# A change to a kernel

A Trainium2 kernel in raw Bass. Each change is traced through the code before it is run; then its result is given, and at the end why.

## The inputs

The reference program's inputs, by name, type and shape:

~~~text
x: float32 [32, 64, 512]
ctx_4096: float32 [32, 64, 512]
fside_Bx32xSxS2_0: float32 [32, 32, 64, 64]
mask_BxSxS2_bk0: bool [32, 64, 64]
g_xattn: float32 [1]
g_ffn: float32 [1]
L0_xattn_Wq: float32 [512, 4096]
L0_xattn_Wk: float32 [512, 4096]
L0_xattn_Wv: float32 [512, 4096]
L0_xattn_Wo: float32 [4096, 512]
L0_ffn_c1_w: float32 [16, 512]
L0_ffn_c2_w: float32 [1792, 16]
L0_ffn_w1: float32 [1792, 512]
L0_ffn_w2t: float32 [1792, 512]
~~~

## The kernel

This version passes the check below. Parts that the changes do not touch are left out, as marked.

~~~python
from contextlib import ExitStack
import numpy as np
import concourse.bass as bass
from concourse import mybir
F32 = mybir.dt.float32
F32R = mybir.dt.float32r
BF16 = mybir.dt.bfloat16
U8 = mybir.dt.uint8
ALU = mybir.AluOpType
ACT = mybir.ActivationFunctionType
AX = mybir.AxisListType
B, S, D, H, DH = 32, 64, 512, 32, 128
INTER, SPARSITY, RANK = 1792, 32, 16
P = 128
PAIRS = B * S // P
HALVES = 2
PPH = PAIRS // HALVES
HTOK = PPH * P
HPG = 2
GROUPS = H // HPG
GC = HPG * DH
ITERS = HALVES * GROUPS
CH = D // P
TB = 512
NTB = HTOK // TB
OUTS = 12
HUS = 2 * OUTS // PPH
PIECE = 1024
RAW = 3
XR = 3
SCALE = float(np.float32(1.0) / np.sqrt(np.float32(DH)))
EPS = 1e-5
MASKED = -1e37
IC = INTER // P
NBLK = INTER // SPARSITY
IB = [(0, 512), (512, 512), (1024, 512), (1536, 256)]
TGRP = [(0, 4), (4, 4), (8, 4), (12, 2)]
X2R = 5
FU = 256
SLOTS = ITERS * PPH
FIRST_SLOT = -PPH
POOL_CONSTS = 4 + SPARSITY
def pieces():
    start = [("wk", 0, PIECE)] + [("ctx", c, PIECE) for c in range(CH)] + [("wv", 0, PIECE)]
    out = [(*q, FIRST_SLOT - 1, "act", "dve") for q in start]
    for s in range(FIRST_SLOT, SLOTS):
        it, i = divmod(s, PPH)
        for at, kind, nxt in ((1, "wq", 1), (4, "wo", 1), (3, "wk", 2), (6, "wv", 2)):
            if i == at and it + nxt < ITERS:
                out.append((kind, it + nxt, PIECE, s, "dve", "pool"))
        if s in (xn_base(1) - 2, xn_base(1) - 1):
            c = CH + 2 * (s - xn_base(1) + 2)
            out += [("ctx", c, PIECE, s, "dve", "dve"), ("ctx", c + 1, PIECE, s, "dve", "dve")]
        if it == ITERS - 1 and i == 0:
            out += [("c1", 0, CH * P, s, "act", "pool"), ("c2", 0, PIECE, s, "act", "dve"),
                    ("c2", 1, INTER - PIECE, s, "act", "dve")]
        if it == ITERS - 1 and 1 <= i < 5:
            out += [("w1", n, PIECE, s, "act", "dve" if n in (1, 4) else "pool")
                    for n in range(2 * i - 2, min(2 * i, 7))]
    out += [("w2", n, PIECE, SLOTS + 3, "act", "pool" if n % 2 else "dve") for n in range(7)]
    return out
def ffn_uses():
    turn = [0, 0]
    def two(base, i, use):
        turn[i] += 1
        return (use, base + (turn[i] - 1) % 2)
    out = [two(0, 0, ("x", 0)), two(0, 0, ("x", 1)), two(0, 0, ("t", 0))]
    out += [two(0, 0, ("sel", 0, k)) for k in range(4)]
    out += [two(0, 0, ("h", 0, k)) for k in range(4)]
    for j in range(PAIRS):
        if j == 0:
            out += [two(4, 1, ("x", 2)), two(4, 1, ("x", 3))]
        for k in range(4):
            if j == 0:
                out.append((("sel", 1, k), 2 + k % 2))
            if j and k == 0:
                out.append((("out", j - 1), 6))
            out.append(two(4, 1, ("ht", j, k)))
            if j and j % 2 == 0 and j + 3 < PAIRS and k == 1:
                out += [two(4, 1, ("x", j + 2)), two(4, 1, ("x", j + 3))]
        if j % 2 == 0 and j + 3 < PAIRS:
            out.append((("t", j // 2 + 1), 7))
        for k in range(4):
            if j + 1 < PAIRS:
                out.append((("h", j + 1, k), k % 2))
            if j + 2 < PAIRS:
                out.append((("sel", j + 2, k), 2 + k % 2))
    out.append((("out", PAIRS - 1), 6))
    return out
def xn_base(half):
    return PPH * (GROUPS * half - 1)
def x_tiles():
    out = []
    for s in range(FIRST_SLOT - 1, SLOTS + 3):
        for half in range(HALVES):
# ... lines 96 to 99 left out
            if 0 <= p < PPH:
                out.append(("res", PPH * half + p, s))
        if s == SLOTS - PPH - 1:
            out += [("ffn", 0, s), ("ffn", 1, s)]
    return out
def psw_uses():
    out = []
    for s in range(FIRST_SLOT, SLOTS + 2):
        if 0 <= s - 2 < SLOTS:
            out.append(("wo", s - 2))
        for half in range(HALVES):
            j = s - xn_base(half)
            if 0 <= j < 4:
                out += [("xn", PPH * half + 2 * j), ("xn", PPH * half + 2 * j + 1)]
    return out
def build(nc, x, ctx_t, bias, mask, gates, wq, wk, wv, wo, c1, c2, w1, w2, out):
    PIECES = pieces()
    piece_no = {(q[0], q[1]): n for n, q in enumerate(PIECES)}
    F_USES = ffn_uses()
# ... lines 119 to 122 left out
        f_before[use] = last_in.get(b)
        last_in[b] = use
    XT = x_tiles()
    xt_no = {(k, t): n for n, (k, t, _) in enumerate(XT)}
    PSW = psw_uses()
    psw_no = {u: n for n, u in enumerate(PSW)}
    n_psw = len(PSW)
    LN_TILES = PAIRS
    x1_dram = nc.dram_tensor("x1_between_halves", [PAIRS, P, D], F32, kind="Internal").ap()
    with ExitStack() as whole:
        def sb(stack, name, shape, dt):
            return stack.enter_context(nc.sbuf_tensor(name, shape, dt))
        def sem(name):
            return whole.enter_context(nc.semaphore(name))
        bank = [whole.enter_context(nc.psum_tensor(f"bank{i}", [P, 512], F32)) for i in range(8)]
        ident = sb(whole, "ident", [P, P], F32)
        raw = [sb(whole, f"raw{i}", [P, PIECE], F32) for i in range(RAW)]
        gate_in = sb(whole, "gate_in", [P, 2], F32)
        gate = sb(whole, "gate_tanh", [P, 2], F32)
        stats = [sb(whole, f"ln_stats{i}", [P, 6], F32) for i in range(2)]
        mv = [sb(whole, f"ln_mean_var{i}", [P, 2], F32) for i in range(2)]
        veps = [sb(whole, f"ln_var_eps{i}", [P, 1], F32) for i in range(2)]
        rstd = [sb(whole, f"ln_rstd{i}", [P, 1], F32) for i in range(2)]
        minus_half = sb(whole, "minus_half", [P, 1], F32)
        xn = [sb(whole, f"xn{i}", [P, D], F32) for i in range(2)]
        rank_w = sb(whole, "earlier_is_larger", [P, SPARSITY], BF16)
        with ExitStack() as st:
            xnt = [sb(st, f"xnt_{n}", [P, CH, HTOK], F32R) for n in ("hi", "lo")]
            ctxt = [sb(st, f"ctxt_{n}", [P, CH, HTOK], F32R) for n in ("hi", "lo")]
            wkvq = {k: [sb(st, f"{k}_{n}", [P, CH, GC], F32R) for n in ("hi", "lo")]
                    for k in ("wk", "wv", "wq")}
            kt, v, bias_in = [None] * 2, [None] * 2, [None] * 2
            def per_iteration(i):
                kt[i] = sb(st, f"kt{i}", [P, HPG, HTOK], F32)
                if i:
                    qt[0] = sb(st, "qt", [P, HPG, HTOK], F32)
                v[i] = sb(st, f"v{i}", [P, PPH, GC], F32)
                bias_in[i] = sb(st, f"bias_in{i}", [P, PPH, HPG * S], F32)
            qt = [None]
            per_iteration(0)
            per_iteration(1)
            qt = qt[0]
            wo_s = [[sb(st, f"wo{i}_{n}", [P, HPG, D], F32R) for n in ("hi", "lo")] for i in range(2)]
            cxo = [[sb(st, f"attn_t{i}_{n}", [P, HPG, P], F32R) for n in ("hi", "lo")] for i in range(2)]
            mask_in = sb(st, "mask_in", [P, PAIRS, S], U8)
            mask_add = sb(st, "mask_add", [P, PAIRS, S], BF16)
            valid = sb(st, "row_has_key", [P, PAIRS], F32)
            bm = [sb(st, f"bias_mask{i}", [P, HPG, S], F32) for i in range(2)]
            sc = [sb(st, f"scores{i}", [P, HPG, S], F32) for i in range(2)]
            ex = [sb(st, f"exp{i}", [P, HPG, S], F32) for i in range(2)]
            negmax = [sb(st, f"negmax{i}", [P, HPG], F32) for i in range(2)]
# ... lines 174 to 179 left out
        with ExitStack() as st:
            w1s = [sb(st, f"w1_{n}", [P, CH * INTER], F32R) for n in ("hi", "lo")]
            c1s = [sb(st, f"c1_{n}", [P, CH, P], F32R) for n in ("hi", "lo")]
            c2s = sb(st, "c2_stacked", [P, INTER], F32R)
            xft, ts, x2 = [None] * 2, [None] * 2, [None] * X2R
            def per_unit(i):
                xft[i] = [sb(st, f"xft{i}_{n}", [P, CH, FU], F32R) for n in ("hi", "lo")]
                ts[i] = sb(st, f"low_rank_stacked{i}", [P, FU], F32R)
                x2[2 * i:2 * i + 2] = [sb(st, f"x1_tile{n}", [P, D], F32) for n in (2 * i, 2 * i + 1)]
            per_unit(0)
            pick = sb(st, "selector", [P, INTER], F32)
            is_max = sb(st, "is_max", [P, NBLK, SPARSITY], BF16)
            first = [sb(st, f"first_max{i}", [P, NBLK, SPARSITY], BF16) for i in range(2)]
            m1 = sb(st, "block_max", [P, NBLK], F32)
            m2 = sb(st, "block_first", [P, NBLK], BF16)
            hm = sb(st, "h_picked", [P, INTER], F32)
            per_unit(1)
            x2[4] = sb(st, "x1_tile4", [P, D], F32)
            hmt = [sb(st, f"h_picked_t_{n}", [P, IC, P], F32R) for n in ("hi", "lo")]
            w2s = sb(st, "w2_hi_lo_by_piece", [P, 7, 2, PIECE], F32R)
        raw_in = [sem(f"dma_raw{i}") for i in range(RAW)]
        bias_sem = [sem(f"dma_bias{i}") for i in range(2)]
# ... lines 202 to 218 left out
        dve_hi = sem("dve_hi")
        dve_lo = sem("dve_lo")
        act_hi = sem("act_hi")
        dve_s = sem("dve_s")
# ... lines 223 to 230 left out
        dve_mask = sem("dve_mask")
        pool_c = sem("pool_const")
        pool_own = sem("pool_own")
        pool_bm = sem("pool_bm")
# ... lines 235 to 246 left out
        dve_t = sem("dve_ffn_t")
# ... lines 248 to 254 left out
        def wait(eng, s, n):
            if n > 0:
                eng.wait_ge(s, n)
        def ring(eng, sems, n):
            eng.wait_ge(sems[n % len(sems)], 16 * (n // len(sems) + 1))
# ... lines 260 to 275 left out
        def source(kind, i):
            if kind == "ctx":
                return ctx_t[i // CH, i % CH]
            if kind in ("wk", "wv", "wq", "wo"):
                return {"wk": wk, "wv": wv, "wq": wq, "wo": wo}[kind][i % GROUPS]
            if kind == "c1":
                return c1
            t = {"w1": w1, "w2": w2, "c2": c2}[kind]
            return t[:, i * PIECE:min((i + 1) * PIECE, t.shape[1])]
# ... lines 285 to 300 left out
        def pieces_to(n, column):
            return sum(q[column] == PIECES[n][column] for q in PIECES[:n + 1])
        def wait_hi(eng, n):
            wait(eng, hi_sem[PIECES[n][4]], pieces_to(n, 4))
        def wait_split(eng, n):
            wait(eng, lo_sem[PIECES[n][5]], pieces_to(n, 5))
        def wait_bank_free(eng, use):
            b = f_before[use]
            if b is None:
                bk = f_bank[use]
                wait(eng, (act_proj, act_proj, dve_s, dve_s, act_pt, dve_clo, dve_psw, dve_psw)[bk],
                     (OUTS * ITERS, OUTS * ITERS, SLOTS, SLOTS, SLOTS, SLOTS, n_psw, n_psw)[bk])
            elif b[0] in ("x", "t", "out"):
                wait(eng, {"x": dve_fx, "t": dve_t, "out": dve_o}[b[0]], b[1] + 1)
            else:
                wait(eng, {"sel": act_i, "h": dve_hm, "ht": dve_hl}[b[0]], 4 * b[1] + b[2] + 1)
        def wait_early_free(eng):
            wait(eng, pe_proj, OUTS * ITERS)
            wait(eng, pe_score, PPH * (ITERS - 1))
            wait(eng, pe_pv, PPH * (ITERS - 1))
            wait(eng, pool_bm, PPH * (ITERS - 1))
        def wait_k_q_free(eng):
            wait(eng, pe_score, SLOTS)
        def wait_late_free(eng):
            wait(eng, pe_psw, n_psw)
            wait(eng, dve_acc, PAIRS)
        @block.sync
        def _(sp):
            todo = []
            def add(slot, order, f):
                todo.append((slot, order, len(todo), f))
            def load_piece(n):
                kind, i, cols = PIECES[n][:3]
                if n >= RAW:
                    wait_split(sp, n - RAW)
                sp.dma_start(raw[n % RAW][:, 0:cols], source(kind, i)).then_inc(raw_in[n % RAW], 16)
            def load_x(n):
                kind, t, _ = XT[n]
                if n >= XR:
                    k0, t0, _ = XT[n - XR]
                    if k0 in ("ln", "ffn"):
                        wait(sp, dve_xn, t0 + 1 + (LN_TILES if k0 == "ffn" else 0))
                    else:
                        wait(sp, dve_acc, t0 + 1)
                if kind == "ffn":
                    sp.wait_ge(x1_out[t], 16)
                sp.dma_start(xt[n % XR][:, :], (x1_dram if kind == "ffn" else x)[t])\
                    .then_inc(xt_in[n % XR], 16)
            def load_bias(it):
                wait(sp, pool_bm, PPH * (it - 1))
                sp.dma_start(bias_in[it % 2][:, :, :], bias[it]).then_inc(bias_sem[it % 2], 16)
            def store_x1(t):
                wait(sp, dve_acc, t + 1)
                sp.dma_start(x1_dram[t], acc[:, t % PPH, :]).then_inc(x1_out[t % PPH], 16)
            def load_x2(t):
                if t >= X2R:
                    sp.wait_ge(out_sem[t % X2R], 16 * (t // X2R))
                elif t < 2:
                    wait_early_free(sp)
                elif t == 2:
                    wait_k_q_free(sp)
                sp.wait_ge(x1_out[t % PPH], 16 * (t // PPH + 1))
                sp.dma_start(x2[t % X2R][:, :], x1_dram[t]).then_inc(x2_in[t % X2R], 16)
            for t in range(2):
                add(PPH * (ITERS - 1), -1, lambda t=t: load_x2(t))
            for t in range(2, X2R):
                add(SLOTS, -1, lambda t=t: load_x2(t))
            add(-97, 0, lambda: sp.dma_start(mask_in[:, :, :], mask).then_inc(mask_sem, 16))
            for n in range(len(PIECES)):
                add(PIECES[n - RAW][3] if n >= RAW else -99, 0, lambda n=n: load_piece(n))
            for n in range(len(XT)):
                add(XT[n - XR][2] if n >= XR else -98, 1, lambda n=n: load_x(n))
            for it in range(ITERS):
                add(PPH * (it - 1), 2, lambda it=it: load_bias(it))
            for t in range(PAIRS):
                it = GROUPS * (t // PPH + 1) - 1
                add(PPH * it + t % PPH + 4, -2, lambda t=t: store_x1(t))
            todo.sort(key=lambda a: a[:3])
            for item in todo[:2 * RAW]:
                item[3]()
            sp.dma_start(gate_in[:, :], gates).then_inc(gate_sem, 16)
            for item in todo[2 * RAW:]:
                item[3]()
            for t in range(PAIRS):
                wait(sp, dve_o, t + 1)
                sp.dma_start(out[t], x2[t % X2R][:, :]).then_inc(out_sem[t % X2R], 16)
                if t + X2R < PAIRS:
                    load_x2(t + X2R)
            for k in range(X2R):
                sp.wait_ge(out_sem[k], 16 * len(range(k, PAIRS, X2R)))
            for k in range(PPH):
                sp.wait_ge(x1_out[k], 16 * HALVES)
        @block.gpsimd
        def _(pool):
            pool.memset(ident[:, :], 0.0).then_inc(pool_own, 1)
            for i in range(2):
                pool.memset(pb[i][:, :, :], 0.0).then_inc(pool_c, 1)
            pool.memset(minus_half[:, :], -0.5).then_inc(pool_c, 1)
            for t in range(SPARSITY):
                pool.memset(rank_w[:, t:t + 1], float(SPARSITY - t)).then_inc(pool_c, 1)
            wait(pool, pool_own, 1)
            pool.affine_select(out=ident[:, :], in_=ident[:, :], compare_op=ALU.not_equal, fill=1.0,
                               base=0, pattern=[[-1, P]], channel_multiplier=1).then_inc(pool_c, 1)
            own = [1]
            def do_rstd(n):
                wait(pool, dve_stat, n + 1)
                wait(pool, dve_xn, n - 1)
                pool.tensor_scalar(veps[n % 2][:, :], mv[n % 2][:, 1:2], EPS, None, ALU.add)\
                    .then_inc(pool_own, 1)
                own[0] += 1
                wait(pool, pool_own, own[0])
                pool.tensor_tensor(rstd[n % 2][:, :], veps[n % 2][:, :], minus_half[:, :], ALU.pow)\
                    .then_inc(pool_rstd, 1)
            def do_bm(s):
                it, p = divmod(s, PPH)
                if s == 0:
                    wait(pool, dve_mask, 2)
                if p == 0:
                    ring(pool, bias_sem, it)
                wait(pool, dve_s, s - 1)
                tile = PPH * (it // GROUPS) + p
                pool.tensor_tensor(
                    bm[s % 2][:, :, :], bias_in[it % 2][:, p, :].rearrange("p (h k) -> p h k", h=HPG),
                    mask_add[:, tile, :].unsqueeze(1).broadcast_to([P, HPG, S]), ALU.add)\
                    .then_inc(pool_bm, 1)
            def do_lo(n):
                kind, i, cols = PIECES[n][:3]
                hi, lo = dest(kind, i)
                wait_hi(pool, n)
                pool.tensor_tensor(lo, raw[n % RAW][:, 0:cols], hi.bitcast(F32), ALU.subtract)\
                    .then_inc(pool_lo, 1)
            def rank(t):
                wait(pool, dve_e, t + 1)
                pool.tensor_tensor(is_max[:, :, :], is_max[:, :, :],
                                   rank_w[:, :].unsqueeze(1).broadcast_to([P, NBLK, SPARSITY]), ALU.mult)\
                    .then_inc(pool_e, 1)
            n = 0
            for s in range(FIRST_SLOT - 1, SLOTS + 4):
                for k, t, slot in XT:
                    if k == "ln" and slot == s:
                        do_rstd(t)
                if s == SLOTS - PPH - 1:
# ... lines 443 to 451 left out
                if s == SLOTS + 3:
                    rank(1)
                while n < len(PIECES) and PIECES[n][3] == s:
                    if PIECES[n][5] == "pool":
                        do_lo(n)
                    n += 1
            for j in range(PAIRS):
                if j % 2 and j + 4 < PAIRS:
                    do_rstd(LN_TILES + j + 3)
                    do_rstd(LN_TILES + j + 4)
# ... lines 462 to 464 left out
        def _(act):
            n = [0]
            def his(s):
                while n[0] < len(PIECES) and PIECES[n[0]][3] == s:
                    kind, i, cols, _, by, _ = PIECES[n[0]]
                    if by == "act":
                        wait_dest_free(act, kind, i)
                        ring(act, raw_in, n[0])
                        act.activation(dest(kind, i)[0], raw[n[0] % RAW][:, 0:cols], ACT.Copy)\
                            .then_inc(act_hi, 1)
                    n[0] += 1
# ... lines 476 to 478 left out
            def evac(n):
# ... lines 480 to 486 left out
                elif k < 8:
                    j = k - 4
                    wait(act, pe_pv, PPH * (it - 1))
                    o = v[it % 2][:, 2 * j:2 * j + 2, :].rearrange("p a b -> p (a b)")
                else:
                    tb, h = divmod(k - 8, HPG)
                    wait(act, pe_score, PPH * (it - 1) + (tb + 1) * (TB // P))
                    o = qt[:, h, tb * TB:(tb + 1) * TB]
                act.activation(o, b, ACT.Copy).then_inc(act_proj, 1)
            def exps(s):
                wait(act, dve_max, s + 1)
                wait(act, dve_p, s - 1)
                for h in range(HPG):
                    last = act.activation(ex[s % 2][:, h, :], sc[s % 2][:, h, :], ACT.Exp,
                                          bias=negmax[s % 2][:, h:h + 1], scale=1.0,
                                          accum_out=rsum[s % 2][:, h:h + 1])
                last.then_inc(act_exp, 1)
            def probs_t(s):
                wait(act, pe_pt, s + 1)
                wait(act, pe_pv, s - 1)
                act.activation(pt[s % 2][:, :, :].rearrange("p a b -> p (a b)"), bank[4][:, 0:HPG * P],
                               ACT.Copy).then_inc(act_pt, 1)
            def chi(s):
                wait(act, pe_pv, s + 1)
                if s >= 2:
                    wait(act, pe_psw, psw_no[("wo", s - 2)] + 1)
                act.activation(cxo[s % 2][0][:, :, :].rearrange("p a b -> p (a b)"),
                               bank[5][:, 0:HPG * P], ACT.Copy).then_inc(act_chi, 1)
            def xhi(t):
                n = psw_no[("xn", t)]
                wait(act, pe_psw, n + 1)
                if t >= PPH:
                    wait(act, pe_proj, OUTS * GROUPS)
                p = t % PPH
                act.activation(xnt[0][:, :, p * P:(p + 1) * P],
                               bank[6 + n % 2][:, :].rearrange("p (c t) -> p c t", c=CH),
                               ACT.Copy).then_inc(act_xhi, 1)
            def fx_hi(t):
                wait(act, pe_x, t + 1)
                wait(act, pe_h, 4 * (2 * (t // 2) - 2))
                u, a = divmod(t, 2)
                act.activation(xft[u % 2][0][:, :, a * P:(a + 1) * P],
                               bank[f_bank[("x", t)]][:, :].rearrange("p (c t) -> p c t", c=CH),
                               ACT.Copy).then_inc(act_fx, 1)
            def sel(t, k):
                wait(act, dve_e, t)
                a, w = IB[k]
                wait(act, pe_i, 4 * t + k + 1)
                act.activation(pick[:, a:a + w], bank[f_bank[("sel", t, k)]][:, 0:w], ACT.Copy)\
                    .then_inc(act_i, 1)
            def ht_hi(t, k):
                a, w = TGRP[k]
                wait(act, pe_ht, 4 * t + k + 1)
                if t:
                    wait(act, pe_ou, 4 * (t - 1) + k + 1)
                act.activation(hmt[0][:, a:a + w, :].rearrange("p a b -> p (a b)"),
                               bank[f_bank[("ht", t, k)]][:, 0:w * P], ACT.Copy).then_inc(act_h, 1)
            for s in range(FIRST_SLOT, SLOTS + 2):
                it, i = divmod(s, PPH)
                done = [None] * HUS
                if it + 1 < ITERS:
                    done = [OUTS * (it + 1) + (HUS * i + u) // 2 if (HUS * i + u) % 2 else None
                            for u in range(HUS)]
                for half in range(HALVES):
# ... lines 551 to 579 left out
            fx_hi(3)
            wait_late_free(act)
            for j in range(PAIRS):
                for k in range(4):
                    if j == 0:
                        sel(1, k)
                    ht_hi(j, k)
                    if j and j % 2 == 0 and j + 3 < PAIRS and k == 1:
                        fx_hi(j + 2)
                        fx_hi(j + 3)
                if j == 0:
                    his(SLOTS + 3)
                for k in range(4):
                    if j + 2 < PAIRS:
                        sel(j + 2, k)
        @block.vector
        def _(dve):
            step = [0]
            def link(ins):
                step[0] += 1
                ins.then_inc(dve_step, 1)
                return step[0]
            def after(n):
                dve.wait_ge(dve_step, n)
            def masks():
                dve.wait_ge(mask_sem, 16)
                dve.tensor_scalar(mask_add[:, :, :], mask_in[:, :, :], -MASKED, MASKED, ALU.mult, ALU.add)\
                    .then_inc(dve_mask, 1)
                dve.tensor_reduce(valid[:, :], mask_in[:, :, :], AX.X, ALU.max).then_inc(dve_mask, 1)
            def split(n):
                kind, i, cols, _, by_hi, by_lo = PIECES[n]
                hi, lo = dest(kind, i)
                r = raw[n % RAW][:, 0:cols]
                if by_hi == "dve":
                    wait_dest_free(dve, kind, i)
                    ring(dve, raw_in, n)
                    dve.tensor_copy(hi, r).then_inc(dve_hi, 1)
                if by_lo == "dve":
                    wait_hi(dve, n)
                    if kind != "c2":
                        dve.tensor_tensor(lo, r, hi.bitcast(F32), ALU.subtract).then_inc(dve_lo, 1)
                        return
                    rows = slice(0, 64)
                    dve.tensor_tensor(lo[rows], r[rows], hi[rows].bitcast(F32), ALU.subtract)\
                        .then_inc(dve_lo, 1)
            def ln_stats(n, src):
                wait(dve, dve_xn, n - 1)
                wait(dve, pool_rstd, n - 1)
                a = link(dve.bn_stats(stats[n % 2][:, :], src))
                after(a)
                dve.bn_aggr(mv[n % 2][:, :], stats[n % 2][:, :]).then_inc(dve_stat, 1)
            def ln_norm(n, src, transposed, k):
                wait(dve, pool_rstd, n + 1)
                wait(dve, transposed, k)
                dve.tensor_scalar(xn[n % 2][:, :], src, mv[n % 2][:, 0:1], rstd[n % 2][:, :],
                                  ALU.subtract, ALU.mult).then_inc(dve_xn, 1)
            def scores(s):
                wait(dve, pe_score, s + 1)
                wait(dve, pool_bm, s + 1)
                wait(dve, act_exp, s - 1)
                dve.scalar_tensor_tensor(out=sc[s % 2][:, :, :],
                                         in0=bank[2 + s % 2][:, 0:HPG * S].rearrange("p (h k) -> p h k", h=HPG),
                                         scalar=SCALE, in1=bm[s % 2][:, :, :],
                                         op0=ALU.mult, op1=ALU.add).then_inc(dve_s, 1)
                wait(dve, dve_s, s + 1)
                dve.tensor_reduce(negmax[s % 2][:, :], sc[s % 2][:, :, :], AX.X, ALU.max, negate=True)\
                    .then_inc(dve_max, 1)
            def probs(s):
                tile = PPH * (s // PPH // GROUPS) + s % PPH
                wait(dve, act_exp, s + 1)
                a = link(dve.reciprocal(rinv[s % 2][:, :], rsum[s % 2][:, :]))
                after(a)
                wait(dve, pe_pt, s - 1)
                for q in range(2):
                    r = slice(q * S, (q + 1) * S)
                    last = dve.scalar_tensor_tensor(
                        out=pb[s % 2][r, :, q * S:(q + 1) * S], in0=ex[s % 2][r, :, :],
                        scalar=valid[r, tile:tile + 1],
                        in1=rinv[s % 2][r, :].unsqueeze(2).broadcast_to([S, HPG, S]),
                        op0=ALU.mult, op1=ALU.mult)
                last.then_inc(dve_p, 1)
            def clo(s):
                wait(dve, act_chi, s + 1)
                hi, lo = (t[:, :, :].rearrange("p a b -> p (a b)") for t in cxo[s % 2])
                dve.tensor_tensor(lo, bank[5][:, 0:HPG * P], hi.bitcast(F32), ALU.subtract)\
                    .then_inc(dve_clo, 1)
            def add_wo(s):
# ... lines 667 to 671 left out
                if it % GROUPS == 0:
# ... lines 673 to 675 left out
                    return
                dve.tensor_tensor(acc[:, p, :], acc[:, p, :], b, ALU.add).then_inc(dve_psw, 1)
                if it % GROUPS == GROUPS - 1:
                    m = xt_no[("res", tile)]
                    ring(dve, xt_in, m)
                    wait(dve, dve_psw, n + 1)
                    dve.scalar_tensor_tensor(out=acc[:, p, :], in0=acc[:, p, :], scalar=gate[:, 0:1],
                                             in1=xt[m % XR][:, :], op0=ALU.mult, op1=ALU.add)\
                        .then_inc(dve_acc, 1)
            def xlo(t):
                n = psw_no[("xn", t)]
                p = t % PPH
                wait(dve, act_xhi, t + 1)
                dve.tensor_tensor(xnt[1][:, :, p * P:(p + 1) * P],
                                  bank[6 + n % 2][:, :].rearrange("p (c t) -> p c t", c=CH),
                                  xnt[0][:, :, p * P:(p + 1) * P].bitcast(F32), ALU.subtract)\
                    .then_inc(dve_psw, 1)
            L = LN_TILES
            def f_ln(ts_):
                for t in ts_:
                    if t >= 2:
                        ring(dve, x2_in, t)
                        ln_stats(L + t, x2[t % X2R][:, :])
                    else:
                        ring(dve, xt_in, xt_no[("ffn", t)])
                        ln_stats(L + t, xt[xt_no[("ffn", t)] % XR][:, :])
                for t in ts_:
                    if t >= 2:
                        ln_norm(L + t, x2[t % X2R][:, :], pe_x, t - 1)
                    else:
                        ln_norm(L + t, xt[xt_no[("ffn", t)] % XR][:, :],
                                pe_psw, psw_no[("xn", PAIRS - 2 + t)] + 1)
            def fx_lo(t):
                u, a = divmod(t, 2)
                wait(dve, act_fx, t + 1)
                dve.tensor_tensor(xft[u % 2][1][:, :, a * P:(a + 1) * P],
                                  bank[f_bank[("x", t)]][:, :].rearrange("p (c t) -> p c t", c=CH),
                                  xft[u % 2][0][:, :, a * P:(a + 1) * P].bitcast(F32), ALU.subtract)\
                    .then_inc(dve_fx, 1)
            def low_rank(u):
                wait(dve, pe_t, u + 1)
                wait(dve, pe_i, 4 * 2 * (u - 1))
                b = bank[f_bank[("t", u)]]
                a = link(dve.tensor_copy(ts[u % 2][:, :], b[:, 0:FU]))
                after(a)
                for q in (32, 96):
                    last = dve.tensor_tensor(ts[u % 2][q:q + 32, :], b[q:q + 32, 0:FU],
                                             ts[u % 2][q:q + 32, :].bitcast(F32), ALU.subtract)
                last.then_inc(dve_t, 1)
            blk = pick[:, :].rearrange("p (n k) -> p n k", k=SPARSITY)
            mx_done = [0]
            def block_max(t, k):
                a, w = IB[k]
                wait(dve, act_i, 4 * t + k + 1)
                mx_done[0] = link(dve.tensor_reduce(
                    m1[:, a // SPARSITY:(a + w) // SPARSITY],
                    blk[:, a // SPARSITY:(a + w) // SPARSITY, :], AX.X, ALU.max))
            def mark_max(t):
                after(mx_done[0])
                wait(dve, dve_oh, t)
                dve.tensor_tensor(is_max[:, :, :], blk, m1[:, :].unsqueeze(2).broadcast_to([P, NBLK, SPARSITY]),
                                  ALU.is_equal).then_inc(dve_e, 1)
            def block_rank(t):
                wait(dve, pool_e, t + 1)
                mx_done[0] = link(dve.tensor_reduce(m2[:, :], is_max[:, :, :], AX.X, ALU.max))
            def first_max(t):
                after(mx_done[0])
                wait(dve, dve_hm, 4 * (t - 1))
                dve.tensor_tensor(first[t % 2][:, :, :], is_max[:, :, :],
                                  m2[:, :].unsqueeze(2).broadcast_to([P, NBLK, SPARSITY]),
                                  ALU.is_equal).then_inc(dve_oh, 1)
            def pick_h(t, k):
                a, w = IB[k]
                wait(dve, pe_h, 4 * t + k + 1)
                wait(dve, dve_oh, t + 1)
                wait(dve, pe_ht, 4 * (t - 1) + 4)
                dve.scalar_tensor_tensor(
                    out=hm[:, a:a + w], in0=bank[f_bank[("h", t, k)]][:, 0:w], scalar=0.0,
                    in1=first[t % 2][:, :, :].rearrange("p a b -> p (a b)")[:, a:a + w],
                    op0=ALU.max, op1=ALU.mult).then_inc(dve_hm, 1)
            def ht_lo(t, k):
                a, w = TGRP[k]
                wait(dve, act_h, 4 * t + k + 1)
                hi, lo = (x[:, a:a + w, :].rearrange("p a b -> p (a b)") for x in hmt)
                dve.tensor_tensor(lo, bank[f_bank[("ht", t, k)]][:, 0:w * P], hi.bitcast(F32), ALU.subtract)\
                    .then_inc(dve_hl, 1)
            def finish(t):
                wait(dve, pe_ou, 4 * t + 4)
                if t < 2:
                    ring(dve, x2_in, t)
                dve.scalar_tensor_tensor(out=x2[t % X2R][:, :], in0=bank[6][:, :], scalar=gate[:, 1:2],
                                         in1=x2[t % X2R][:, :], op0=ALU.mult, op1=ALU.add)\
                    .then_inc(dve_o, 1)
            n = 0
            for s in range(FIRST_SLOT - 1, SLOTS + 4):
# ... lines 771 to 776 left out
                    xlo(before[0] + 1)
                if 0 <= s < SLOTS:
                    scores(s)
                if s == FIRST_SLOT:
                    wait(dve, pool_c, POOL_CONSTS)
                    wait(dve, act_gate, 1)
                early = s - (SLOTS - PPH)
                if early == 7:
                    pick_h(0, 0)
                    pick_h(0, 1)
                if early in (9, 10):
                    pick_h(0, early - 7)
                if 0 <= s - 3 < SLOTS and not before:
                    add_wo(s - 3)
                ln = [(t, xt_no[("ln", t)]) for k, t, slot in XT if k == "ln" and slot == s]
                for t, m in ln:
                    ring(dve, xt_in, m)
                    ln_stats(t, xt[m % XR][:, :])
                for t, m in ln:
                    ln_norm(t, xt[m % XR][:, :], pe_psw, psw_no[("xn", t - 2)] + 1 if t >= 2 else 0)
                if 0 <= s < SLOTS:
                    probs(s)
                if early == 3:
                    low_rank(0)
                while n < len(PIECES) and PIECES[n][3] == s < SLOTS:
                    split(n)
                    n += 1
                if s == FIRST_SLOT + 4:
                    masks()
                if 0 <= s - 1 < SLOTS:
                    clo(s - 1)
                if early == -1:
                    f_ln((0, 1))
                if early == 1:
                    fx_lo(0)
                    fx_lo(1)
                if s == SLOTS + 1:
                    f_ln((2, 3))
                if early == 4:
                    for k in range(4):
                        block_max(0, k)
                    mark_max(0)
                if early == 5:
                    block_rank(0)
                if early == 6:
                    first_max(0)
            fx_lo(2)
            fx_lo(3)
            for j in range(PAIRS):
                nxt = j + 1 < PAIRS
                prep = j % 2 == 0 and j + 3 < PAIRS
                if j == 0:
                    for k in range(4):
                        block_max(1, k)
# ... lines 831 to 838 left out
                    first_max(1)
                else:
                    ht_lo(j, 0)
                    ht_lo(j, 1)
# ... lines 843 to 854 left out
                for k in range(4):
                    if nxt:
                        pick_h(j + 1, k)
                    if j + 2 < PAIRS:
                        block_max(j + 2, k)
                    if j == 0 and k:
                        split(n)
                        n += 1
                    if k == 2 and j % 2 and j + 4 < PAIRS:
                        f_ln((j + 3, j + 4))
                if j + 2 < PAIRS:
# ... lines 866 to 868 left out
        def _(pe):
            def three(o, a, b, first_mm, last_mm):
                pe.matmul(o, a[0], b[0], start=first_mm, stop=False)
                pe.matmul(o, a[0], b[1], start=False, stop=False)
                return pe.matmul(o, a[1], b[0], start=False, stop=last_mm)
            def hi_lo(ts_, *idx):
                return [t[idx] for t in ts_]
            full = slice(None)
            def half_output(it, u):
                k, second = divmod(u, 2)
                n = OUTS * it + k
                b = bank[n % 2]
                if not second:
                    wait(pe, act_proj, n - 1)
                    if k % 4 == 0:
                        kind = ("wk", "wv", "wq")[k // 4]
                        wait_split(pe, piece_no[(kind, it)])
                        if k == 0 and it % GROUPS == 0:
                            wait_split(pe, piece_no[("ctx", CH * (it // GROUPS) + CH - 1)])
                        if k == 8 and it % GROUPS == 0:
                            wait(pe, dve_psw, psw_no[("xn", PPH * (it // GROUPS) + PPH - 1)] + 1)
                if 4 <= k < 8:
                    tile = 2 * (k - 4) + second
                    o = b[:, second * GC:(second + 1) * GC]
                    for c in range(CH):
                        mm = three(o, hi_lo(ctxt, full, c, slice(tile * P, (tile + 1) * P)),
                                   hi_lo(wkvq["wv"], full, c, full), c == 0, c == CH - 1)
                else:
                    w, xx = (wkvq["wk"], ctxt) if k < 4 else (wkvq["wq"], xnt)
                    tb, h = divmod(k % 4, HPG)
                    for c in (2 * second, 2 * second + 1):
                        mm = three(b[:, :], hi_lo(w, full, c, slice(h * DH, (h + 1) * DH)),
                                   hi_lo(xx, full, c, slice(tb * TB, (tb + 1) * TB)),
                                   c == 0, c == CH - 1)
                if second:
                    mm.then_inc(pe_proj, 1)
            def scores(s):
                it, p = divmod(s, PPH)
                if p == 0:
                    wait(pe, act_proj, OUTS * (it + 1))
                wait(pe, dve_s, s - 1)
                for q in range(2):
                    cols = slice(p * P + q * S, p * P + (q + 1) * S)
                    for h in range(HPG):
                        mm = pe.matmul(bank[2 + s % 2][q * S:(q + 1) * S, h * S:(h + 1) * S],
                                       qt[:, h, cols], kt[it % 2][:, h, cols], start=True, stop=True)
                mm.then_inc(pe_score, 1)
            def probs_t(s):
                wait(pe, dve_p, s + 1)
                wait(pe, act_pt, s)
                for h in range(HPG):
                    mm = pe.transpose(bank[4][:, h * P:(h + 1) * P], pb[s % 2][:, h, :], ident[:, :])
                mm.then_inc(pe_pt, 1)
            def attend(s):
                it, p = divmod(s, PPH)
                wait(pe, act_pt, s + 1)
                wait(pe, dve_clo, s)
                for h in range(HPG):
                    mm = pe.matmul(bank[5][:, h * P:(h + 1) * P], v[it % 2][:, p, h * DH:(h + 1) * DH],
                                   pt[s % 2][:, h, :], start=True, stop=True)
                mm.then_inc(pe_pv, 1)
            def project_out(s):
                it = s // PPH
                n = psw_no[("wo", s)]
                wait(pe, dve_psw, n - 1)
                if s % PPH == 0:
                    wait_split(pe, piece_no[("wo", it)])
                wait(pe, dve_clo, s + 1)
                for h in range(HPG):
                    mm = three(bank[6 + n % 2][:, :], hi_lo(cxo[s % 2], full, h, full),
                               hi_lo(wo_s[it % 2], full, h, full), h == 0, h == HPG - 1)
                mm.then_inc(pe_psw, 1)
            def transpose_x(t):
                n = psw_no[("xn", t)]
                wait(pe, dve_psw, n - 1)
                wait(pe, dve_xn, t + 1)
                for c in range(CH):
                    mm = pe.transpose(bank[6 + n % 2][:, c * P:(c + 1) * P], xn[t % 2][:, c * P:(c + 1) * P],
                                      ident[:, :])
                mm.then_inc(pe_psw, 1)
            def f_transpose_x(t):
                wait_bank_free(pe, ("x", t))
                wait(pe, dve_xn, LN_TILES + t + 1)
                for c in range(CH):
                    mm = pe.transpose(bank[f_bank[("x", t)]][:, c * P:(c + 1) * P],
                                      xn[t % 2][:, c * P:(c + 1) * P], ident[:, :])
                mm.then_inc(pe_x, 1)
            def low_rank(u):
                wait_bank_free(pe, ("t", u))
                wait(pe, dve_fx, 2 * u + 2)
                if u == 0:
                    wait_split(pe, piece_no[("c1", 0)])
                for c in range(CH):
                    mm = three(bank[f_bank[("t", u)]][:, 0:FU], hi_lo(c1s, full, c, full),
                               hi_lo(xft[u % 2], full, c, full), c == 0, c == CH - 1)
                mm.then_inc(pe_t, 1)
            def selector(t, k):
                u, a = divmod(t, 2)
                wait_bank_free(pe, ("sel", t, k))
                wait(pe, dve_t, u + 1)
                if t == 0 and k == 0:
                    wait_split(pe, piece_no[("c2", 1)])
                c0, w = IB[k]
                pe.matmul(bank[f_bank[("sel", t, k)]][:, 0:w], ts[u % 2][:, a * P:(a + 1) * P],
                          c2s[:, c0:c0 + w], start=True, stop=True).then_inc(pe_i, 1)
            def hidden(t, k, cs):
                u, a = divmod(t, 2)
                c0, w = IB[k]
                if cs[0] == 0:
                    wait_bank_free(pe, ("h", t, k))
                    wait(pe, dve_fx, t + 1)
                    if t == 0:
                        for n in range(c0 * CH // PIECE, (c0 + w) * CH // PIECE):
                            wait_split(pe, piece_no[("w1", n)])
                for c in cs:
                    col = c0 * CH + c * w
                    mm = three(bank[f_bank[("h", t, k)]][:, 0:w],
                               hi_lo(xft[u % 2], full, c, slice(a * P, (a + 1) * P)),
                               hi_lo(w1s, full, slice(col, col + w)), c == 0, c == CH - 1)
                if cs[-1] == CH - 1:
                    mm.then_inc(pe_h, 1)
            def transpose_h(t, k):
                a, w = TGRP[k]
                wait_bank_free(pe, ("ht", t, k))
                wait(pe, dve_hm, 4 * t + k + 1)
                for c in range(a, a + w):
                    mm = pe.transpose(bank[f_bank[("ht", t, k)]][:, (c - a) * P:(c - a + 1) * P],
                                      hm[:, c * P:(c + 1) * P], ident[:, :])
                mm.then_inc(pe_ht, 1)
            def output(t, k):
                a, w = TGRP[k]
                if k == 0:
                    wait_bank_free(pe, ("out", t))
                wait(pe, dve_hl, 4 * t + k + 1)
                if t == 0:
                    for n in range(a // 2, (a + w + 1) // 2):
                        wait_split(pe, piece_no[("w2", n)])
                for c in range(a, a + w):
                    o = (c % 2) * D
                    wh, wl = (w2s[:, c // 2, q, o:o + D] for q in range(2))
                    mm = three(bank[6][:, :], hi_lo(hmt, full, c, full), (wh, wl), c == 0, c == IC - 1)
                mm.then_inc(pe_ou, 1)
            def filler(i, u):
                if (i, u) == (0, 2):
                    f_transpose_x(0)
                    f_transpose_x(1)
                if (i, u) == (2, 2):
                    low_rank(0)
                if (i, u) in ((3, 2), (4, 0)):
                    selector(0, 4 - 2 * (u // 2) - 2)
                    selector(0, 4 - 2 * (u // 2) - 1)
                if i == 4 and u:
                    hidden(0, 0, (2 * u - 2, 2 * u - 1))
                if i in (5, 7, 8):
                    hidden(0, (i - 3) // 2 if i < 8 else 3, ((0,), (1, 2), (3,))[u])
            wait(pe, pool_c, POOL_CONSTS)
            for s in range(FIRST_SLOT, SLOTS + 2):
                it, i = divmod(s, PPH)
                if it + 1 < ITERS:
                    unit = lambda u: half_output(it + 1, HUS * i + u)
                else:
                    unit = lambda u: filler(s - PPH * (ITERS - 1), u)
                if 0 <= s < SLOTS:
                    scores(s)
                unit(0)
                if 0 <= s - 1 < SLOTS:
                    probs_t(s - 1)
                unit(1)
                if 0 <= s - 1 < SLOTS:
                    attend(s - 1)
                unit(2)
                if 0 <= s - 2 < SLOTS:
                    project_out(s - 2)
                for half in range(HALVES):
                    j = s - xn_base(half)
                    if 0 <= j < 4:
                        transpose_x(PPH * half + 2 * j)
                        transpose_x(PPH * half + 2 * j + 1)
            for j in range(PAIRS):
                prep = j % 2 == 0 and j + 3 < PAIRS
                if j == 0:
                    f_transpose_x(2)
                    f_transpose_x(3)
                for k in range(4):
                    if j == 0:
                        selector(1, k)
                    if j:
                        output(j - 1, k)
                    transpose_h(j, k)
                    if j and prep and k == 1:
                        f_transpose_x(j + 2)
                        f_transpose_x(j + 3)
                if prep:
                    low_rank(j // 2 + 1)
                for k in range(4):
                    if j + 1 < PAIRS:
                        hidden(j + 1, k, range(CH))
                    if j + 2 < PAIRS:
                        selector(j + 2, k)
            for k in range(4):
                output(PAIRS - 1, k)
_ORDER = ["x", "ctx_t", "bias", "mask", "gates", "wq", "wk", "wv", "wo", "c1", "c2", "w1", "w2"]
def layouts(a):
    def cols(w):
        return w.reshape(CH, P, GROUPS, GC).transpose(2, 1, 0, 3).reshape(GROUPS, P, CH * GC)
    gates = np.concatenate([np.broadcast_to(a["g_xattn"].reshape(1, 1), (P, 1)),
                            np.broadcast_to(a["g_ffn"].reshape(1, 1), (P, 1))], axis=1)
    bias = a["fside_Bx32xSxS2_0"].reshape(HALVES, PPH, 2, GROUPS, HPG, S, S)
    bias = bias.transpose(0, 3, 2, 5, 1, 4, 6).reshape(ITERS, P, PPH, HPG * S)
    mask = a["mask_BxSxS2_bk0"].reshape(PAIRS, P, S).transpose(1, 0, 2)
    c1 = np.zeros((D, 4, 32), np.float32)
    c1[:, :, :RANK] = a["L0_ffn_c1_w"].T[:, None, :]
    c2 = np.zeros((4, 32, INTER), np.float32)
    c2[:, :RANK, :] = a["L0_ffn_c2_w"].T[None]
    w1 = a["L0_ffn_w1"].T.reshape(CH, P, INTER).transpose(1, 0, 2)
    return {
        "x": a["x"].reshape(PAIRS, P, D),
# ... lines 1086 to 1094 left out
        "c2": c2.reshape(P, INTER),
        "w1": np.concatenate([w1[:, :, c:c + w].reshape(P, CH * w) for c, w in IB], axis=1),
        "w2": a["L0_ffn_w2t"].reshape(IC, P, D).transpose(1, 0, 2).reshape(P, IC * D),
    }
def kernel(**inputs):
# ... lines 1100 to 1104 left out
    for name in _ORDER:
        a = np.ascontiguousarray(laid[name])
        arrays[f"in_{name}"] = a
        args.append(nc.dram_tensor(f"in_{name}", a.shape, mybir.dt.from_np(a.dtype), kind="ExternalInput").ap())
    out = nc.dram_tensor("out_0", [PAIRS, P, D], F32, kind="ExternalOutput").ap()
# ... lines 1110 to 1113 left out
~~~

## The check

Each version is built for the chip and then run in the instruction-level simulator with its race detector on. The run must end, and the outputs must be finite and agree with the reference within bounds. A version can fail by a data race, a semaphore race, a deadlock, NaN or inf, wrong values, a read of memory that it has not written, or a refusal by the build. The simulator fills memory that was never written with NaN and refuses most reads of bytes that still belong to an earlier tile. The race detector takes semaphore waits and drains, with what follows from them, as order. Queue order serves between TensorE's matmuls and transposes, except in the row-tile case below; on another engine it does not order a compute instruction's write after an earlier compute instruction's read, whatever the distance. It also counts as data races, when nothing orders them, two engines on one PSUM bank and 32-partition quadrant, reads included; two matmuls from different row tiles of one tiling mode into one bank and quadrant; and two Pool instructions in which different Q7 cores both read or both write the same 16 partitions, the cores being counted from each operand's start partition. A wait on an engine's compute instruction covers its earlier compute instructions. Most reads of SBUF or PSUM bytes last written under another tensor's name are refused, padding included.

## Change 1, to the kernel above

~~~diff
--- before.py
+++ after.py
@@ -39,7 +39,7 @@
 FU = 256
 SLOTS = ITERS * PPH
 FIRST_SLOT = -PPH
-POOL_CONSTS = 4 + SPARSITY
+POOL_CONSTS = 8 + SPARSITY
 def pieces():
     start = [("wk", 0, PIECE)] + [("ctx", c, PIECE) for c in range(CH)] + [("wv", 0, PIECE)]
     out = [(*q, FIRST_SLOT - 1, "act", "dve") for q in start]
@@ -54,9 +54,8 @@
         if it == ITERS - 1 and i == 0:
             out += [("c1", 0, CH * P, s, "act", "pool"), ("c2", 0, PIECE, s, "act", "dve"),
                     ("c2", 1, INTER - PIECE, s, "act", "dve")]
-        if it == ITERS - 1 and 1 <= i < 5:
-            out += [("w1", n, PIECE, s, "act", "dve" if n in (1, 4) else "pool")
-                    for n in range(2 * i - 2, min(2 * i, 7))]
+        if it == ITERS - 1 and i:
+            out.append(("w1", i - 1, PIECE, s, "act", "dve" if i in (1, 4) else "pool"))
     out += [("w2", n, PIECE, SLOTS + 3, "act", "pool" if n % 2 else "dve") for n in range(7)]
     return out
 def ffn_uses():
@@ -144,6 +143,7 @@
         veps = [sb(whole, f"ln_var_eps{i}", [P, 1], F32) for i in range(2)]
         rstd = [sb(whole, f"ln_rstd{i}", [P, 1], F32) for i in range(2)]
         minus_half = sb(whole, "minus_half", [P, 1], F32)
+        less_hi = sb(whole, "rows_less_hi", [P, 1], F32)
         xn = [sb(whole, f"xn{i}", [P, D], F32) for i in range(2)]
         rank_w = sb(whole, "earlier_is_larger", [P, SPARSITY], BF16)
         with ExitStack() as st:
@@ -396,6 +396,8 @@
             for i in range(2):
                 pool.memset(pb[i][:, :, :], 0.0).then_inc(pool_c, 1)
             pool.memset(minus_half[:, :], -0.5).then_inc(pool_c, 1)
+            for q in range(4):
+                pool.memset(less_hi[q * 32:(q + 1) * 32, :], -float(q % 2)).then_inc(pool_c, 1)
             for t in range(SPARSITY):
                 pool.memset(rank_w[:, t:t + 1], float(SPARSITY - t)).then_inc(pool_c, 1)
             wait(pool, pool_own, 1)
@@ -619,9 +621,8 @@
                     if kind != "c2":
                         dve.tensor_tensor(lo, r, hi.bitcast(F32), ALU.subtract).then_inc(dve_lo, 1)
                         return
-                    rows = slice(0, 64)
-                    dve.tensor_tensor(lo[rows], r[rows], hi[rows].bitcast(F32), ALU.subtract)\
-                        .then_inc(dve_lo, 1)
+                    dve.scalar_tensor_tensor(out=lo, in0=hi.bitcast(F32), scalar=less_hi[:, :],
+                                             in1=r, op0=ALU.mult, op1=ALU.add).then_inc(dve_lo, 1)
             def ln_stats(n, src):
                 wait(dve, dve_xn, n - 1)
                 wait(dve, pool_rstd, n - 1)
@@ -718,10 +719,8 @@
                 b = bank[f_bank[("t", u)]]
                 a = link(dve.tensor_copy(ts[u % 2][:, :], b[:, 0:FU]))
                 after(a)
-                for q in (32, 96):
-                    last = dve.tensor_tensor(ts[u % 2][q:q + 32, :], b[q:q + 32, 0:FU],
-                                             ts[u % 2][q:q + 32, :].bitcast(F32), ALU.subtract)
-                last.then_inc(dve_t, 1)
+                dve.tensor_tensor(ts[u % 2][64:128, :], b[64:128, 0:FU],
+                                  ts[u % 2][64:128, :].bitcast(F32), ALU.subtract).then_inc(dve_t, 1)
             blk = pick[:, :].rearrange("p (n k) -> p n k", k=SPARSITY)
             mx_done = [0]
             def block_max(t, k):
@@ -798,12 +797,15 @@
                     probs(s)
                 if early == 3:
                     low_rank(0)
+                if early >= 0:
+                    if s - 1 < SLOTS:
+                        clo(s - 1)
                 while n < len(PIECES) and PIECES[n][3] == s < SLOTS:
                     split(n)
                     n += 1
                 if s == FIRST_SLOT + 4:
                     masks()
-                if 0 <= s - 1 < SLOTS:
+                if 0 <= s - 1 and early < 0:
                     clo(s - 1)
                 if early == -1:
                     f_ln((0, 1))
@@ -1019,8 +1021,10 @@
                     selector(0, 4 - 2 * (u // 2) - 1)
                 if i == 4 and u:
                     hidden(0, 0, (2 * u - 2, 2 * u - 1))
-                if i in (5, 7, 8):
-                    hidden(0, (i - 3) // 2 if i < 8 else 3, ((0,), (1, 2), (3,))[u])
+                if i == 6 and u:
+                    hidden(0, 1, (2 * u - 2, 2 * u - 1))
+                if i >= 8:
+                    hidden(0, i - 6, ((0,), (1, 2), (3,))[u])
             wait(pe, pool_c, POOL_CONSTS)
             for s in range(FIRST_SLOT, SLOTS + 2):
                 it, i = divmod(s, PPH)
@@ -1028,7 +1032,8 @@
                     unit = lambda u: half_output(it + 1, HUS * i + u)
                 else:
                     unit = lambda u: filler(s - PPH * (ITERS - 1), u)
-                if 0 <= s < SLOTS:
+                last = s - (SLOTS - PPH)
+                if 0 <= s < SLOTS and last <= 0:
                     scores(s)
                 unit(0)
                 if 0 <= s - 1 < SLOTS:
@@ -1036,6 +1041,8 @@
                 unit(1)
                 if 0 <= s - 1 < SLOTS:
                     attend(s - 1)
+                if 0 <= last < PPH - 1:
+                    scores(s + 1)
                 unit(2)
                 if 0 <= s - 2 < SLOTS:
                     project_out(s - 2)
~~~

### Trace

1. Hunks in order.
- a: `POOL_CONSTS` 36 to 40; semaphore `pool_c`.
- b: `w1` piece n moves to slot offset n+1 of the last iteration (offsets count from slot 248, "early"); lo by DVE for n = 0, 3; `raw`, `w1s`, `act_hi`, `dve_lo`, `pool_lo`.
- c, d: new `less_hi` [128,1] F32 in `whole`; four Pool memsets, values 0, -1, 0, -1 per 32 rows.
- e: `c2` lo step becomes a full-height `scalar_tensor_tensor` into `c2s`.
- f: `low_rank` makes rows 64:128 of `ts` the lo part; `dve_t`.
- g: `clo(s-1)` moves ahead of `split` for early >= 0; `dve_clo`, bank 5.
- h: `hidden(0,k)` moves to fillers 4, 6, 8, 9; `pe_h`.
- i: PE `scores` 249..255 issue one slot early; banks 2, 3, `pe_score`, `qt`, `kt`.

2. Count of `pool_c`: 2 (`pb`) + 1 + 4 + 32 + 1 (`affine_select`) = 40 = 8 + 32. DVE passes `wait(dve, pool_c, POOL_CONSTS)` at `FIRST_SLOT`, long before the `c2` split at slot 248, so `less_hi` is written under its name before the read. The four memsets write disjoint 16-partition groups, so no two Pool instructions share one; earlier `pool_c` waits are all for the full count. Growth is 4 bytes plus padding; the total cannot be formed with buffers left out.

3. Values. `dest` is left out; `c2s` is one buffer, and the old `lo[rows] = r - hi` on rows 0:64 shows hi and lo name the same bytes. New: `hi * less_hi + r` gives r (written as F32R, so hi again) on rows 0:32 and 64:96, and r - hi on 32:64 and 96:128: c2 = hi, lo, hi, lo. `ts` = hi, hi, lo, lo after hunk f. The four row blocks give hi·hi, hi·lo, lo·hi, lo·lo, the full product. Old pattern: c2 lo, lo, hi, hi against ts hi, lo, hi, lo, the same four terms. All SBUF inputs start at partition 0; in `low_rank` one input is PSUM, one SBUF, both from partition 64 over 64 rows. `after(a)` still orders copy before subtract. One `dve_lo` and one `dve_t` increment each, as before.

4. `clo` coverage: early < 0 covers s = 1..247 (clo 0..246); early >= 0 covers s = 248..256 (clo 247..255). Each runs once, in order.

5. PE score coverage: normal path s = 0..248; early path last = 0..6 gives 249..255. Does `scores(s+1)` overwrite bank `2+(s+1)%2` too soon? `wait(pe, dve_s, s)` means DVE `scores(s-1)`, the last reader of that bank, is done; it was already needed for `attend(s-1)`. `qt` and `kt[1]` of iteration 31 are covered by the p == 0 wait `act_proj >= 384` at slot 248.

6. Do the FFN uses of banks 2, 3 clash? In `ffn_uses`, x0, x1, t0, sel(0,*), h(0,*) alternate on banks 0, 1; banks 2, 3 are first used by sel(1,k) behind `dve_s >= SLOTS`. No overlap with scores.

7. Fillers against w1 pieces. `hidden(0,k)` needs pieces: k=0 `range(0,2)`, k=1 `range(2,4)`, k=2 `range(4,6)`, k=3 `range(6,7)` (1536·4/1024 = 6 to 7). Pieces 0, 1 split at early 1, 2; 2, 3 at 3, 4; 4, 5 at 5, 6; 6 at 7. The fillers sit at 4, 6, 8, 9, each after its pieces. The loop reaches s = 257, i = 9, so `hidden(0, 3, ...)` is issued, `pe_h` still counting 1..4 in order.

8. Does `pick_h` wait on something behind it? DVE, early 7 (s = 255): `scores(255)`, then `pick_h(0,0)`, `pick_h(0,1)` needing `pe_h >= 2`, issued at PE filler 6. That needs bank 1 free: h1 follows sel3... the alternation is x0 b0, x1 b1, t b0, sel0 b1, sel1 b0, sel2 b1, sel3 b0, h0 b1, h1 b0, h2 b1, h3 b0. So h0 waits `act_i >= 3`, h1 waits `act_i >= 4`, both met by the selectors at fillers (3,2), (4,0); piece 3 is split by DVE at early 4. `hidden(0,2)` at PE s = 256 waits `dve_hm >= 1`, met at early 7. DVE early 9 (s = 257) `pick_h(0,2)` waits `pe_h >= 3`: PE s = 256 runs unit(0), `probs_t(255)` (`dve_p >= 256`, early 7), unit(1), `attend(255)` (`dve_clo >= 255`, early 7), unit(2). No wait on early 9. `hidden(0,3)` at s = 257 waits `dve_hm >= 2` and piece 6 (Pool, slot 255). `project_out(255)` follows, waiting `dve_psw` from `add_wo(253)` at DVE s = 256 and `dve_clo >= 256` at s = 256. DVE early 10 waits `pe_h >= 4`, which depends on none of that. Closed.

9. Loads. `load_piece(n)` sits at slot `PIECES[n-3][3]` and waits `wait_split(sp, n-3)`. Order at the end: wo(31) earlier, c1, c2.0, c2.1 (248), w1.0 (249) ... w1.6 (255), w2.0..6 (259). w1.0..2 load at SP slot 248 behind c1, c2 splits; w1.3 at 249, w1.6 at 252; w2.0, w2.1, w2.2 at SP slots 253, 254, 255 behind w1.4, w1.5, w1.6 (all Pool). Does a blocked SP hold anything these splits need? `store_x1(8+k)` is at slot 252+k, order -2. w1.6 is loaded at slot 252 after `store_x1(8)`, which waits `dve_acc >= 9`: `add_wo(248)` at DVE s = 251. That needs `project_out(248)` at PE s = 250, with no use of w1.6. SP slot 251 loads w1.5 behind w1.2's split (Pool slot 251), which needs ACT `his(251)` only. Residual `xt` loads: `add_wo(248+k)` needs ("res", 8+k); their slots come from `x_tiles`, partly left out. A load registered at the previous tile's slot waits at worst behind a piece split of the same or an earlier slot; the tight case is load w1.6 at SP slot 252 waiting DVE's split of w1.3 at s = 252, ahead of a `load_x` at slot 252 whose tile is three residual uses later. DVE s = 252 does not need it.

10. The moved `clo`: at s = 248, `clo(247)` waits `act_chi >= 248`, which follows `attend(247)` at PE s = 248, needing `dve_p >= 248`, `dve_clo >= 247`, both earlier. ACT's order of `chi` and `his` is in unprinted lines; since DVE splits now come after `clo`, a cycle needs `chi(s-1)` behind a `his` that waits on this slot's DVE split. `his(248)` rings pieces c1, c2.0, c2.1, loaded behind older splits; `his(249)` w1.0 needs c1's Pool split; `his(250)` w1.1 needs c2.0, DVE slot 248. Each waits on an earlier slot.

11. Earlier end of scores: `wait_k_q_free` waits `pe_score >= 256`, unchanged in meaning. `wait_dest_free` is left out; w1 pieces only move later, except none earlier than before (n+1 >= n//2+1). `pieces_to` recomputes all counts from `PIECES`. The Pool `rank(0)` slot is in unprinted lines; Pool `do_lo` at slots 250, 251, 253..255 waits on ACT's hi, whose loads trail by three pieces, and `do_bm(s)` waits `dve_s >= s-1` as before.

12. Weighing. Counts agree, the values form the full product, and no cycle closes on printed lines. The riskiest new access is PE `scores(s+1)` writing bank 2 or 3 a slot early, closed by `wait(pe, dve_s, s - 1)`; next is the `less_hi` read, closed by the `pool_c` wait at 40. Residual doubt lies in a cycle through unprinted ACT, Pool and `x_tiles` ordering. The forecast is a pass.

Verdict before the run: it passes the check (chance of passing: 82 in 100).

### Result

The version failed with a data race.

~~~text
RaceCondition: Serialization hazard (Pool instruction with Q7 core 2 writing SBUF partitions 32-47 then Pool instruction with Q7 core 0 writing SBUF partitions 32-47): the earlier instruction is Pool instruction #8 and engine Pool is only synchronized with Pool instructions through #4 when the current instruction issues; two Q7 cores both reading, or both writing, the same 16 SBUF partitions at the same time can corrupt data and hang the Pool engine (seen on trn2 hardware). Make the Pool engine wait for the earlier instruction's completion before it issues the current one.
Earlier instruction:
I-620 :  PL Memset out=[dt.float32@minus_half_set:[[1, 128], [1, 1]]] mode=Const constant=3204448256  update:S[pool_const]++1
Current instruction:
I-622 :  PL Memset out=[dt.float32@rows_less_hi_set+32:[[1, 32], [1, 1]]] mode=Const constant=3212836864  update:S[pool_const]++1
~~~

## Trying a fix

Step 2 compares only the four `less_hi` memsets with one another; the message pairs one with a full-height memset. `minus_half` (Pool #8, I-620) covers 128 partitions from 0, so Q7 core 2 writes partitions 32-47. The q = 1 memset (I-622) starts at partition 32; cores are counted from there, so core 0 writes 32-47. Different tensor bytes do not help, and no wait stands between: Pool is synchronized only through #4. Change 1's slice `less_hi[q * 32:(q + 1) * 32, :]` set this off. The same slip recurs for q = 2 and 3, and again afterwards, where the full-height `rank_w` memsets return to cores 2 to 7. A repair that keeps the four memsets on Pool, where they are, must order both borders of the loop. `pool_c` stands at 2 + 1 = 3 before it and 3 + 4 = 7 after it, so two waits suffice; the slices themselves are disjoint.

~~~diff
--- before.py
+++ after.py
@@ -397,6 +397,8 @@
                 pool.memset(pb[i][:, :, :], 0.0).then_inc(pool_c, 1)
             pool.memset(minus_half[:, :], -0.5).then_inc(pool_c, 1)
+            wait(pool, pool_c, 3)
             for q in range(4):
                 pool.memset(less_hi[q * 32:(q + 1) * 32, :], -float(q % 2)).then_inc(pool_c, 1)
+            wait(pool, pool_c, 7)
             for t in range(SPARSITY):
                 pool.memset(rank_w[:, t:t + 1], float(SPARSITY - t)).then_inc(pool_c, 1)
~~~

The wait at 3 completes both `pb` memsets and `minus_half`, and with them the earlier `ident` memset; the wait at 7 completes all four slices before `rank_w`. Both count only increments already issued by Pool, later ones follow the waits, and the final count stays 40, so neither a deadlock nor a semaphore race arises. The remaining risk is a second fault hidden behind this early stop, in the moved scores, pieces or `clo`, through left-out lines. Chance of passing: 84 in 100.

The patched version passed the check.

The pass shows that the two waits suffice and that the hunks build and run together; that the second border needed one too follows from the rule, since no version with the first wait alone was run. The patched version was not run on a chip. The patch cures the fault: `less_hi`, its readers and the count of 40 stay. It gives up the overlap of Pool memsets across those two borders only. The first wait could also stand after the q = 0 memset, which keeps cores 0 and 1 on their own partitions.

## Why change 1 failed

The rule that decides the case comes from the check: two Pool instructions in which different Q7 cores both read or both write the same 16 partitions need a wait or an explicit drain between them, whatever the tensors. Before the change the printed Pool operands all started at partition 0, so each 16-partition group kept one core and the memsets needed no wait.

The message reports corruption and hangs on trn2. The Trainium skill, GPSIMD Engine Reference, agrees that consecutive Pool instructions are no barrier between cores.

The trace in hindsight. Step 2 went wrong: "The four memsets write disjoint 16-partition groups, so no two Pool instructions share one". The first half holds among the four; the conclusion does not. The step never compared them with their Pool neighbours, the full-height `pb`, `minus_half` and `rank_w` memsets, and it never counted cores from the start partition.

In the failing version the first Pool wait is `wait(pool, pool_own, 1)`, after all of these memsets; the patched version has one on each side of the loop.

Step 12 then weighed only the read of `less_hi`, not its writes. The count of 40 is right. In step 8, "needs bank 1 free" is a slip: `("h", 0, 1)` uses bank 0, as the step's own list shows.

To carry over. When a change adds a Pool instruction, count its Q7 cores from each operand's start partition and compare them with every unwaited Pool instruction before and after it, on any tensor. Where different cores both read or both write the same 16 partitions, the two instructions need a wait or an explicit drain between them, or one belongs on another engine.
